# A change to a kernel

A Trainium2 kernel in raw Bass. Each change is traced through the code before it is run; then its result is given, and at the end why.

## The inputs

From the reference program:

~~~python
kernel_name = 'mk_prb_d2_jaxref_r8_4d9aff'
~~~

The reference program's inputs, by name, type and shape:

~~~text
L0_attn_x: float32 [4, 1024, 256]
L0_attn_w_dq: float32 [256, 96]
L0_attn_g_q: float32 [96]
L0_attn_w_uq: float32 [96, 3072]
L0_attn_w_dkv: float32 [256, 64]
L0_attn_w_kr: float32 [256, 64]
L0_attn_g_kv: float32 [64]
L0_attn_w_uk: float32 [64, 2048]
L0_attn_w_uv: float32 [64, 2048]
L0_attn_w_o: float32 [2048, 256]
L0_ffn_W0: float32 [1024, 256]
L0_ffn_bias0: float32 [1024]
L0_ffn_W1: float32 [256, 1024]
L0_ffn_bias1: float32 [256]
L1_attn_W_q: float32 [256, 256]
L1_attn_W_kv: float32 [256, 256]
L1_attn_W_o: float32 [256, 256]
L1_ffn_gate_w: float32 [256, 768]
L1_ffn_up_w: float32 [256, 768]
L1_ffn_down_w: float32 [768, 256]
L1_ffn_gate_scale: float32 [768]
L1_ffn_up_scale: float32 [768]
L1_ffn_down_scale: float32 [256]
~~~

## The kernel

This version passes the check below. Parts that the changes do not touch are left out, as marked.

~~~python
from contextlib import ExitStack
import concourse.bass as bass
from concourse import mybir
F32 = mybir.dt.float32
F16 = mybir.dt.float16
BF16 = mybir.dt.bfloat16
U32 = mybir.dt.uint32
ALU = mybir.AluOpType
ACT = mybir.ActivationFunctionType
AX_X = mybir.AxisListType.X
P = 128
HALF = 512
# ... lines 13 to 17 left out
def two_layer_kernel(nc, a, out):
    B, S, D = a["x"].shape
    T = S // P
    QL, KL, ROPE = 96, 64, 64
    LAT = QL + KL + ROPE
    NP = a["w_pe"].shape[1]
# ... lines 24 to 27 left out
    NF1 = F1 // P
    DC = D // P
    STEPS = 2 * T
    TASKS = 3 * T
    LAST = NP // 2 - 1
    with ExitStack() as ctx:
# ... lines 34 to 37 left out
        ps = ctx.enter_context(nc.psum_tensor("ps", [P, 8, HALF], F32))
# ... lines 39 to 46 left out
        cos_t = sb("cos_t", [P, T, 32], F32)
        sin_t = sb("sin_t", [P, T, 32], F32)
        gq = sb("gq", [QL, 1], F32)
        ge = sb("ge", [P, 1], F32)
        go = sb("go", [P, 1], F32)
# ... lines 52 to 54 left out
        gate_s = sb("gate_s", [P, NF1], F32)
        up_s = sb("up_s", [P, NF1], F32)
        down_s = sb("down_s", [P, D], F32)
        eps = sb("eps", [P, 3], F32)
        wlat_h, wlat_l = (sb(f"wlat_{x}", [P, DC, LAT], F16) for x in "hl")
        wq_h, wq_l = (sb(f"wq_{x}", [QL, NP, 3, P], F16) for x in "hl")
# ... lines 61 to 66 left out
        up_w = sb("up_w", [P, DC, F1], F16)
        down_w = sb("down_w", [P, NF1, D], F16)
        xb = sb("xb", [P, T, D], F32)
        xT_h, xT_l = (sb(f"xT_{x}", [P, DC, S], F16) for x in "hl")
        qT_h, qT_l = (sb(f"qT_{x}", [QL, S], F16) for x in "hl")
        kTe_h, kTe_l, kTo_h, kTo_l = (sb(f"kT{x}", [P, S], F16) for x in ("eh", "el", "oh", "ol"))
        kT_h, kT_l = [kTe_h, kTo_h], [kTe_l, kTo_l]
        v_h, v_l = (sb(f"v_{x}", [P, T, KL], F16) for x in "hl")
# ... lines 75 to 84 left out
        rr = sb("rr", [P, 2, T], F32)
# ... lines 86 to 91 left out
        reg_p = sb("reg_p", [P, 4096], F32)
# ... lines 93 to 95 left out
        reg_t = sb("reg_t", [P, 2048], F32)
# ... lines 97 to 99 left out
        s_uqT = reg_p[:, 0:1536].rearrange("p (h n) -> p h n", h=H)
        s_ukT = reg_p[:, 1536:2560].rearrange("p (h n) -> p h n", h=H)
        s_uvT = reg_p[:, 2560:3584].rearrange("p (h n) -> p h n", h=H)
        s_lat = reg_p[:, 3584:3584 + 448].rearrange("p (k n) -> p k n", k=DC)
        s_wq = reg_q[0:QL, 0:3072].rearrange("p (r j n) -> p r j n", r=NP, j=3)
# ... lines 105 to 107 left out
        s_up = reg_p[:, 0:1536]
        xb_flat = xb[:, :, :].rearrange("p t n -> p (t n)")
        s_down = xb_flat[:, 0:1536]
        s_o1 = xb_flat[:, 1536:2048].rearrange("p (k n) -> p k n", k=DC)
        s_ft = reg_t[:, 1024:1536].rearrange("p (k n) -> p k n", k=DC)
        s_gt = reg_t[:, 1536:2048].rearrange("p (k n) -> p k n", k=DC)
# ... lines 114 to 116 left out
        lat = reg_a[:, 0:T * LAT].rearrange("p (t n) -> p t n", t=T)
        kcat = reg_a[:, 1792:1792 + T * 192].rearrange("p (t n) -> p t n", t=T)
        qn = reg_a[:, 3328:3328 + T * QL].rearrange("p (t n) -> p t n", t=T)
        ropet = reg_t[:, 0:4 * T * 32].rearrange("p (j t n) -> p j t n", j=4, t=T)
# ... lines 121 to 123 left out
        prob = reg_p[:, :].rearrange("p (j n) -> p j n", j=4)
        pT_h = reg_t[:, 0:1024].bitcast(F16).rearrange("p (j n) -> p j n", j=2)
        pT_l = reg_t[:, 1024:2048].bitcast(F16).rearrange("p (j n) -> p j n", j=2)
        o_sb = reg_o[:, :].rearrange("p (t n) -> p t n", t=T)
        spec = reg_p[:, :].rearrange("p (t n) -> p t n", t=T)
# ... lines 129 to 133 left out
        fin = reg_t[:, 1024:2048].rearrange("p (j i n) -> p j i n", j=2, i=2)
        sT_h = reg_o[:, 6656:6912].bitcast(F16).rearrange("p (j k n) -> p j k n", j=2, k=2)
        sT_l = reg_o[:, 6912:7168].bitcast(F16).rearrange("p (j k n) -> p j k n", j=2, k=2)
        fT_h = reg_o[:, 0:3072].bitcast(F16).rearrange("p (f n) -> p f n", f=NF1)
        fT_l = reg_o[:, 3072:6144].bitcast(F16).rearrange("p (f n) -> p f n", f=NF1)
        N = {}
        def per_row(name, n):
            s = sem(name)
            N[id(s)] = n
            return s
# ... lines 144 to 146 left out
        in_rot = sem("in_rot")
        in_sum = sem("in_sum")
        in_up = sem("in_up")
        in_down = sem("in_down")
# ... lines 151 to 156 left out
        w_cp = sem("w_cp")
        w_hi = sem("w_hi")
        w_lo = sem("w_lo")
        w_qz = sem("w_qz")
        x_in = sem("x_in")
        xb_in = sem("xb_in")
        row_free = sem("row_free")
        stored = [sem("stored0"), sem("stored1")]
        ln = [{k: per_row(f"ln{i}_{k}", n) for k, n in
               (("stat", T), ("mv", T), ("sd", 2), ("rstd", 2), ("xn", T), ("tr", 4), ("hi", 4), ("lo", 4))}
              for i in range(2)]
        lat_mm = per_row("lat_mm", T)
        lat_ev = per_row("lat_ev", T)
# ... lines 170 to 175 stand in the diff
        kq_tr = per_row("kq_tr", 6)
        kq_hi = per_row("kq_hi", 6)
        kq_lo = per_row("kq_lo", 6)
        q_mm = per_row("q_mm", 6 * NP)
        q_ev = per_row("q_ev", 6 * NP)
        q_add = per_row("q_add", 4 * NP)
        q_hi = per_row("q_hi", 4 * NP)
        q_lo = per_row("q_lo", 4 * NP)
        qk_done = per_row("qk_done", STEPS * NP)
        max_done = per_row("max_done", STEPS * NP)
        exp_done = per_row("exp_done", STEPS * NP)
        pt_ready = per_row("pt_ready", TASKS * NP)
        pt_hi = per_row("pt_hi", TASKS * NP)
# ... lines 189 to 210 left out
        g_mm = per_row("g_mm", 2 * NF1)
        u_mm = per_row("u_mm", 2 * NF1)
        g_act = per_row("g_act", 2 * NF1)
        fz_done = per_row("fz_done", 2 * NF1)
        f_hi = per_row("f_hi", 2 * NF1)
        f_lo = per_row("f_lo", 2 * NF1)
# ... lines 217 to 224 left out
        def wait(eng, s, b, n):
            eng.wait_ge(s, b * N[id(s)] + n)
        def bank(i, n=HALF):
            return ps[:, i, 0:n]
        ORDER = [T - 1 - k // 2 if k % 2 == 0 else k // 2 for k in range(T)]
        def step_of(s):
            i = ORDER[s % T]
            return s % STEPS // T, i, 1 + (i >= T // 2)
        def o_slot(i):
            return {0: 0, 1: 1, T - 2: 2, T - 1: 3}.get(i, i - 2)
        def tasks_before(s):
            return 3 * (s // 2) + 2 * (s % 2)
        def first(dp):
            return isinstance(dp, int) and dp == 0
        def last(dp):
# ... lines 240 to 252 stand in the diff
        @block.sync
        def _(sp):
            def load(done, *pairs):
                for dst, src in pairs:
                    sp.dma_start(dst, src).then_inc(done, 16)
            def flat_k(w, k):
                return w.rearrange("p (k n) -> p k n", k=k)
            def by_rows(w):
                return w.rearrange("(k p) n -> p k n", p=P)
            load(in_gate, (flat_k(s_gate, DC), by_rows(a["gate_w"])))
            load(in_small, (ident[:, :], a["consts"][0]), (s_mask, a["consts"][3]), (s_lat, a["w_lat"]),
                 (gq[:, :], a["g_q"]), (gkv[0:KL, :], a["g_kv"]), (gkv[KL:P, :], a["g_kv"]))
            sp.wait_ge(w_const, 1)
            load(in_small, (ge[0:KL, :], a["g_kv"]), (go[KL:P, :], a["g_kv"]))
            load(x_in, (xn, a["x"][0].rearrange("(t p) n -> p t n", p=P)))
# ... lines 268 to 286 stand in the diff
                    sp.wait_ge(row_free, b * T + t + 2)
                    sp.dma_start(out[b, t * P:(t + 1) * P, :], outb[:, t % 2, :]).then_inc(stored[t % 2], 16)
                for s in stored:
                    sp.wait_ge(s, b * (16 * T // 2) + 16 * T // 2)
            with sp.Fori(0, B - 1) as b:
                wait(sp, ln[1]["tr"], b, 4)
                load(x_in, (xn, a["x"][b + 1].rearrange("(t p) n -> p t n", p=P)))
                store(b)
                load(xb_in, (xb[:, :, :], a["x"][b + 1].rearrange("(t p) n -> p t n", p=P)))
            store(B - 1)
        @block.tensor
        def _(pe):
            def product3(o, l_h, l_l, r_h, r_l, start=True, stop=True):
# ... lines 300 to 302 left out
            def fold_queries():
                pe.wait_ge(in_query, 16 * 5)
                for h in range(H):
                    mm = nc.tensor.matmul(ps[0:QL, h // 8, h % 8 * 64:h % 8 * 64 + 64], s_uqT[:, h, :], s_ukT[:, h, :],
# ... lines 307 to 332 left out
            def turn(b, L, g):
                wait(pe, L["xn"], b, 2 * g + 2)
                if g >= 2:
                    wait(pe, L["lo"], b, g - 1)
                for k in range(DC):
                    for j in range(2):
                        tr = nc.tensor.transpose(ps[:, 2 + g % 2, 256 * k + P * j:256 * k + P * j + P],
                                                 xn[:, 2 * g + j, k * P:(k + 1) * P], ident[:, :])
                tr.then_inc(L["tr"], 1)
            def latent(b, t):
                wait(pe, ln[0]["lo"], b, 4 if t < 2 else t // 2 + 1)
                if t >= 2:
                    wait(pe, lat_ev, b, t - 1)
                for k in range(DC):
                    tt = slice(t * P, (t + 1) * P)
                    mm = product3(bank(2 + t % 2, LAT), xT_h[:, k, tt], xT_l[:, k, tt], wlat_h[:, k, :],
# ... lines 349 to 359 stand in the diff
                tr.then_inc(kq_tr, 1)
            def query(b, pair, j, where):
                half, r = j // 3, (2, 0, 1)[j % 3]
                hs = slice(HALF * half, HALF * half + HALF)
                product3(bank(where), wq_h[:, pair, r, :], wq_l[:, pair, r, :], qT_h[:, hs], qT_l[:, hs]).then_inc(q_mm, 1)
# ... lines 365 to 372 stand in the diff
                for c in range(banks):
                    w = min((i + 1) * P - c * HALF, HALF)
                    o = ps[:, 2 * (s % 2) + c, 0:w]
                    k_h, k_l = kT_h[head][:, c * HALF:c * HALF + w], kT_l[head][:, c * HALF:c * HALF + w]
                    mm = product3(o, l_h, l_l, k_h, k_l, stop=(c < banks - 1))
                    if c == banks - 1:
                        mm = nc.tensor.matmul(o[:, w - P:w], identb[:, :], maskb[:, :], start=False, stop=True)
                mm.then_inc(qk_done, 1)
            def turn_probs(b, dp, s):
                head, i, banks = step_of(s)
                wait(pe, exp_done, b, dp * 2 * STEPS + s + 1)
                for c in range(banks):
                    n = tasks_before(s) + c
# ... lines 386 to 391 left out
            def values(b, dp, s):
                head, i, banks = step_of(s)
# ... lines 394 to 397 left out
                o = ps[:, 6, slot * KL:(slot + 1) * KL]
# ... lines 399 to 402 left out
            def double_pair(b, dp):
                for s in range(2 * STEPS):
# ... lines 405 to 409 left out
                    if j is not None and not (last(dp) and r == 1):
                        wait(pe, q_ev, b, dp * 12 + 6 * r + 6 + j)
                        query(b, 2 * dp + r + 1, j, 7)
# ... lines 413 to 422 left out
            def project(b, t):
# ... lines 424 to 426 left out
                for r in range(NP):
                    rs_ = slice(r * P, (r + 1) * P)
# ... lines 429 to 431 left out
            def hidden(b, n):
# ... lines 433 to 435 left out
                for k in range(DC):
                    for w in (w0_h, w0_l):
                        mm = nc.tensor.matmul(bank(4 + n % 2), w[:, k, f * P:(f + 1) * P],
                                              xT_h[:, k, half * HALF:(half + 1) * HALF],
# ... lines 440 to 452 left out
            def spectra(b, t):
                wait(pe, ln[1]["lo"], b, t // 2 + 1)
                if t >= 2:
                    wait(pe, sp_sq, b, t - 1)
                for k in range(DC):
                    tt = slice(t * P, (t + 1) * P)
                    mm = product3(bank(4 + t % 2), xT_h[:, k, tt], xT_l[:, k, tt], wsp_h[:, k, :], wsp_l[:, k, :],
                                  start=(k == 0), stop=(k == DC - 1))
                mm.then_inc(sp_mm, 1)
            def gate_up(b, n):
                half, f = n // NF1, n % NF1
# ... lines 464 to 466 left out
                for w, at, done in ((gate_w, 0, g_mm), (up_w, 2, u_mm)):
                    for k in range(DC):
                        for x in (xT_h, xT_l):
                            mm = nc.tensor.matmul(bank(at + n % 2), w[:, k, f * P:(f + 1) * P],
                                                  x[:, k, half * HALF:(half + 1) * HALF],
# ... lines 472 to 491 left out
            def outputs(b, t):
                wait(pe, yt_lo, b, t + 1)
                wait(pe, f_lo, b, 2 * NF1)
# ... lines 495 to 499 left out
                for f in range(NF1):
                    for x in (fT_h, fT_l):
                        mm = nc.tensor.matmul(ps[:, t % 2, D:2 * D], x[:, f, t * P:(t + 1) * P], down_w[:, f, :],
                                              start=(f == 0 and x is fT_h), stop=(f == NF1 - 1 and x is fT_l))
                mm.then_inc(l1_mm, 1)
            def first_query(b, j):
                wait(pe, kq_lo, b, min(j + 5, 6))
                if j >= 2:
                    wait(pe, q_ev, b, j - 1)
                query(b, 0, j, 2 + j % 2)
            def ahead(b, items):
                for kind, n in items:
                    if kind == "turn":
                        turn(b, ln[0], n)
                    elif kind == "latent":
# ... lines 515 to 521 stand in the diff
                with pe.Fori(1, LAST) as dp:
                    double_pair(b, dp)
                double_pair(b, LAST)
                for s in range(2 * STEPS, 2 * STEPS + 4):
                    if s < 2 * STEPS + 3:
                        turn_probs(b, LAST, s - 3)
                    values(b, LAST, s - 4)
                wait(pe, o_done, b, NP * STEPS // 4)
                turn_out(b, 0)
                for t in range(T):
                    hidden(b, 2 * t)
                    hidden(b, 2 * t + 1)
                    if t + 1 < T:
# ... lines 535 to 538 left out
                turn(b, ln[1], 0)
                turn(b, ln[1], 1)
                feed_out(b, T - 2)
                feed_out(b, T - 1)
                for t in range(T):
                    spectra(b, t)
                    if t == 2 or t == 3:
                        turn(b, ln[1], t)
                for n in range(2 * NF1):
                    gate_up(b, n)
                for t in range(T + 2):
# ... lines 550 to 553 left out
                    if t >= 2:
                        if following:
                            ahead(b + 1, AHEAD[t][0])
                        outputs(b, t - 2)
                        if following:
                            ahead(b + 1, AHEAD[t][1])
                if following:
# ... lines 561 to 563 left out
            for g in range(4):
                turn(0, ln[0], g)
            fold_queries()
            pe.wait_ge(w_lo, 1)
            for t in range(T):
                latent(0, t)
            for n in range(6):
                turn_latent(0, n)
# ... lines 572 to 583 left out
        def _(act):
            def copy(o, i, **kw):
                return nc.scalar.activation(o, i, ACT.Copy, **kw)
            def fold_queries():
                act.wait_ge(in_query, 16 * 5)
                act.wait_ge(w_mm, 1)
                for e in range(2):
                    src = ps[0:QL, 0:2, :].rearrange("p c (r e n) -> p (c r) e n", e=2, n=64)[:, :, e, :]
                    copy(s_wq[:, :, e, 64 * e:64 * e + 64], src).then_inc(w_cp, 1)
# ... lines 593 to 606 left out
            def roots(b, L, half):
                wait(act, L["mv"], b, 4 * half + 4)
                hs = slice(4 * half, 4 * half + 4)
                nc.scalar.activation(sd[:, hs], mv[:, hs, 1], ACT.Sqrt, bias=eps[:, 0:1]).then_inc(L["sd"], 1)
            def turned(b, L, g):
                wait(act, L["tr"], b, g + 1)
                copy(xT_h[:, :, 256 * g:256 * g + 256], ps[:, 2 + g % 2, :].rearrange("p (k n) -> p k n", k=DC)).then_inc(L["hi"], 1)
            def latent(b, t):
                wait(act, lat_mm, b, t + 1)
                src = bank(2 + t % 2)
                nc.scalar.activation(qn[:, t, :], src[:, 0:QL], ACT.Square, accum_out=ss[:, 0, t:t + 1])
                nc.scalar.activation(kcat[:, t, 0:KL], src[:, QL:QL + KL], ACT.Square, accum_out=ss[:, 1, t:t + 1])
                copy(lat[:, t, :], src[:, 0:LAT]).then_inc(lat_ev, 1)
                if t == T - 1:
                    wait(act, lat_ev, b, T)
                    nc.scalar.activation(rs[:, 0, :], ss[:, 0, :], ACT.Sqrt, bias=eps[:, 1:2], scale=1.0 / QL)
                    nc.scalar.activation(rs[:, 1, :], ss[:, 1, :], ACT.Sqrt, bias=eps[:, 1:2], scale=1.0 / KL).then_inc(lat_sd, 1)
            def turn_latent(b, n):
                if n == 0:
# ... lines 626 to 635 stand in the diff
            def query_hi(b, before, r, i):
                half, e = i // 2, i % 2
                wait(act, q_add, b, before + i + 1)
                copy(QT[:, r, e, 0, half * HALF:(half + 1) * HALF], qt[1 + e][:, half, :]).then_inc(q_hi, 1)
            def exponent(b, dp, s):
                head, i, banks = step_of(s)
                wait(act, max_done, b, dp * 2 * STEPS + s + 1)
                if not (first(dp) and s < 4):
                    wait(act, pt_ready, b, dp * 2 * TASKS + tasks_before(s - 3))
                if s % 4 == 0 and not (first(dp) and s < STEPS):
                    wait(act, o_done, b, dp * 2 * (STEPS // 4) + s // 4 - STEPS // 4 + 1)
                w = (i + 1) * P
                sum_slot = s % STEPS // 4 * 4 + o_slot(i)
# ... lines 649 to 651 left out
            def probs_hi(b, dp, s):
                head, i, banks = step_of(s)
                if not (first(dp) and s < 2):
                    wait(act, pv_done, b, dp * 2 * STEPS + s - 1)
                for c in range(banks):
                    n = tasks_before(s) + c
                    w = min((i + 1) * P - c * HALF, HALF)
                    wait(act, pt_ready, b, dp * 2 * TASKS + n + 1)
                    copy(pT_h[:, s % 2, c * HALF:c * HALF + w], bank(3 + n % 3, w)).then_inc(pt_hi, 1)
# ... lines 661 to 669 left out
            def out_hi(b, t):
                for c in range(2):
# ... lines 672 to 674 left out
                    copy(pT_h[:, t % 2, c * HALF:(c + 1) * HALF], bank(2 * (t % 2) + c)).then_inc(ot_hi, 1)
            def gelu(b, n):
                half, f = n // NF0, n % NF0
                wait(act, ff_mm, b, n + 1)
                nc.scalar.activation(dT[:, f, half * HALF:(half + 1) * HALF], bank(4 + n % 2), ACT.Gelu,
                                     bias=bias0[:, f:f + 1], scale=1 / WUP).then_inc(ff_act, 1)
            def ahead(b, items):
                for kind, n in items:
                    if kind == "turn":
                        turned(b, ln[0], n)
                    elif kind == "latent":
                        latent(b, n)
                    elif kind == "turn_latent":
                        turn_latent(b, n)
            def row(b, following):
# ... lines 690 to 719 left out
                for n in range(2 * NF1 + 1):
                    if n < 2 * NF1:
                        f = n % NF1
# ... lines 723 to 726 left out
                    if n:
                        half, f = (n - 1) // NF1, (n - 1) % NF1
                        wait(act, fz_done, b, n)
                        copy(fT_h[:, f, half * HALF:(half + 1) * HALF], fz[:, (n - 1) % 2, :]).then_inc(f_hi, 1)
                if following:
                    for half in range(2):
                        roots(b + 1, ln[0], half)
                for t in range(1, T + 2):
# ... lines 735 to 740 left out
                    if following and t in AHEAD:
                        ahead(b + 1, AHEAD[t][0] + AHEAD[t][1])
                if following:
# ... lines 744 to 752 left out
            for t in range(T):
                latent(0, t)
            for n in range(6):
                turn_latent(0, n)
# ... lines 757 to 763 left out
        def _(dve):
            tt, ts, stt = nc.vector.tensor_tensor, nc.vector.tensor_scalar, nc.vector.scalar_tensor_tensor
            nc.vector.memset(ge[:, :], 1.0)
            nc.vector.memset(go[:, :], 1.0).then_inc(w_const, 1)
# ... lines 768 to 770 left out
            ts(gq[:, :], gq[:, :], WUP, None, ALU.mult).then_inc(w_const, 1)
            ts(gkv[:, :], gkv[:, :], WUP, None, ALU.mult).then_inc(w_const, 1)
            nc.vector.tensor_copy(identb[:, :], ident[:, :]).then_inc(w_cast, 1)
            nc.vector.tensor_copy(maskb[:, :], s_mask).then_inc(w_cast, 1)
            def round_float8(w, o, m, before):
                n = before * ROUND
                def done(ins):
                    nonlocal n
                    n += 1
                    ins.then_inc(w_qz, 1)
                    dve.wait_ge(w_qz, n)
                o = o[:, :, :].rearrange("p k n -> p (k n)")
                for c in range(2):
                    cs = slice(c * CHUNK, (c + 1) * CHUNK)
                    w_ = w[:, cs]
                    done(ts(m.bitcast(U32), w_.bitcast(U32), 0x7F800000, None, ALU.bitwise_and))
                    done(ts(m, m, 2.0 ** -6, 1.5 * 2.0 ** 20, ALU.max, ALU.mult))
                    done(tt(w_, w_, m, ALU.add))
                    done(tt(w_, w_, m, ALU.subtract))
                    done(tt(m, w_, w_, ALU.mult))
                    done(ts(m, m, 448.0 ** 2, 3e38, ALU.is_gt, ALU.mult))
                    done(ts(m, m, 3e38, 0.0, ALU.mult, ALU.mult))
                    done(tt(o[:, cs], w_, m, ALU.add))
            def split_weights(before, *parts):
                for n, (o, src, scale, h) in enumerate(parts):
                    dve.wait_ge(w_hi, before + n + 1)
                    stt(out=o, in0=src, scalar=scale, in1=h, op0=ALU.mult, op1=ALU.subtract).then_inc(w_lo, 1)
            def stats(b, L, t):
                src = xn if L is ln[0] else xb
                nc.vector.bn_stats(bnst[:, t, :], src[:, t, :]).then_inc(L["stat"], 1)
# ... lines 801 to 804 left out
            def normalise(b, L, half):
                src = xn if L is ln[0] else xb
                wait(dve, L["sd"], b, half + 1)
                hs = slice(4 * half, 4 * half + 4)
                nc.vector.reciprocal(rstd[:, hs], sd[:, hs]).then_inc(L["rstd"], 1)
                wait(dve, L["rstd"], b, half + 1)
                for t in range(4 * half, 4 * half + 4):
                    ts(xn[:, t, :], src[:, t, :], mv[:, t, 0:1], rstd[:, t:t + 1], ALU.subtract, ALU.mult).then_inc(L["xn"], 1)
            def turned_lo(b, L, g):
                wait(dve, L["hi"], b, g + 1)
                gs_ = slice(256 * g, 256 * g + 256)
                tt(xT_l[:, :, gs_], ps[:, 2 + g % 2, :].rearrange("p (k n) -> p k n", k=DC), xT_h[:, :, gs_],
                   ALU.subtract).then_inc(L["lo"], 1)
# ... lines 818 to 846 stand in the diff
                half = j // 3
                wait(dve, q_mm, b, before + j + 1)
                if j % 3 == 0 and lo_before is not None:
                    wait(dve, q_lo, b, lo_before + 2 * half + 2)
                table = (st, ct_e, ct_o)[j % 3]
                tt(qt[j % 3][:, half, :], bank(where), table[:, half * HALF:(half + 1) * HALF], ALU.mult).then_inc(q_ev, 1)
            def maxima(b, dp, s):
                head, i, banks = step_of(s)
                wait(dve, qk_done, b, dp * 2 * STEPS + s + 1)
                w = (i + 1) * P
                nc.vector.tensor_reduce(negmax[:, s % STEPS:s % STEPS + 1],
                                        ps[:, 2 * (s % 2):2 * (s % 2) + banks, :].rearrange("p c n -> p (c n)")[:, 0:w],
                                        AX_X, ALU.max, negate=True).then_inc(max_done, 1)
            def probs_lo(b, dp, s):
                head, i, banks = step_of(s)
                for c in range(banks):
                    n = tasks_before(s) + c
                    w = min((i + 1) * P - c * HALF, HALF)
                    wait(dve, pt_hi, b, dp * 2 * TASKS + n + 1)
                    cs = slice(c * HALF, c * HALF + w)
                    tt(pT_l[:, s % 2, cs], bank(3 + n % 3, w), pT_h[:, s % 2, cs], ALU.subtract).then_inc(pt_lo, 1)
# ... lines 868 to 870 left out
            def out_ev(b, dp, s):
                head, i, banks = step_of(s)
# ... lines 873 to 875 left out
                col = (2 * dp + r) * P + KL * head
                near = slice(1, 3) if 2 <= i < T - 2 else slice(0, 4, 3)
                tt(o_sb.rearrange("p (g v) n -> p g v n", v=2)[:, near, :, bass.ds(col, KL)],
                   bank(6, 4 * KL).rearrange("p (g v n) -> p g v n", g=2, v=2),
                   rinv[:, s // 4 % 2, :].rearrange("p (g v) -> p g v", v=2).unsqueeze(3).broadcast_to([P, 2, 2, KL]),
                   ALU.mult).then_inc(o_done, 1)
# ... lines 882 to 888 left out
                    if not (first(dp) and s < 3):
                        probs_lo(b, dp, s - 3)
                    if s % 4 == 2 and not (first(dp) and s < 6):
                        sums(b, dp, s - 3)
                    j, r = Q_AT.get(s % STEPS), s // STEPS
                    if j is not None and not (last(dp) and r == 1):
                        query_ev(b, dp * 12 + 6 * r + 6, j, 7, dp * 8 + 4 * r)
            def out_lo(b, t):
                for c in range(2):
                    wait(dve, ot_hi, b, 2 * t + c + 1)
                    cs = slice(c * HALF, (c + 1) * HALF)
                    tt(pT_l[:, t % 2, cs], bank(2 * (t % 2) + c), pT_h[:, t % 2, cs], ALU.subtract).then_inc(ot_lo, 1)
            def ahead(b, items):
# ... lines 902 to 910 stand in the diff
            def row(b, following):
                double_pair(b, 0)
                with dve.Fori(1, LAST) as dp:
                    double_pair(b, dp)
                double_pair(b, LAST)
                probs_lo(b, LAST, 2 * STEPS - 3)
                probs_lo(b, LAST, 2 * STEPS - 2)
                probs_lo(b, LAST, 2 * STEPS - 1)
                sums(b, LAST, 2 * STEPS - 1)
                out_ev(b, LAST, 2 * STEPS - 1)
                out_lo(b, 0)
                dve.wait_ge(xb_in, b * 16 + 16)
                for t in range(T):
# ... lines 924 to 926 left out
                    stt(out=xb[:, t, :], in0=bank(6 + t % 2, D), scalar=1 / WUP, in1=xb[:, t, :], op0=ALU.mult,
                        op1=ALU.add).then_inc(op_add, 1)
                for t in range(T):
# ... lines 930 to 932 left out
                    stt(out=e16[:, t % 2, :], in0=bank(t % 2, D), scalar=1 / WUP, in1=bias1[:, :], op0=ALU.mult,
                        op1=ALU.add).then_inc(fe_ev, 1)
                    wait(dve, fe_ev, b, t + 1)
                    tt(xb[:, t, :], xb[:, t, :], e16[:, t % 2, :], ALU.add).then_inc(fe_add, 1)
# ... lines 937 to 945 left out
                for t in range(T):
# ... lines 947 to 949 left out
                    nc.vector.tensor_reduce(ss2[:, t, :].rearrange("p (j h) -> p j h", j=2),
                                            sq[:, t % 2, :].rearrange("p (j c h) -> p j h c", j=2, h=16),
                                            AX_X, ALU.add).then_inc(sp_ss, 1)
                wait(dve, sp_sd, b, 1)
                nc.vector.reciprocal(rr2[:, :, :], rs2[:, :, :]).then_inc(sp_rr, 1)
                for n in range(2 * NF1 + 1):
                    if n < 2 * NF1:
                        f = n % NF1
                        wait(dve, g_act, b, n + 1)
                        wait(dve, u_mm, b, n + 1)
                        if n >= 2:
                            wait(dve, f_lo, b, n - 1)
                        stt(out=fz[:, n % 2, :], in0=bank(2 + n % 2), scalar=up_s[:, f:f + 1], in1=sil[:, n % 2, :],
                            op0=ALU.mult, op1=ALU.mult).then_inc(fz_done, 1)
                    if n:
                        half, f = (n - 1) // NF1, (n - 1) % NF1
# ... lines 966 to 973 stand in the diff
                            stats(b + 1, ln[0], t)
                        if t >= 1:
                            means(b + 1, ln[0], t - 1)
                for t in range(T + 2):
                    if t < T:
                        wait(dve, cs_mm, b, t + 1)
                        if t >= 2:
                            wait(dve, yt_tr, b, t - 1)
                            wait(dve, cs_y, b, 2 * t - 2)
                        c_ps = bank(4 + t % 2, D)
                        tt(prod[:, t % 2, :], spec[:, t, 0:D], c_ps, ALU.mult)
                        tt(cross[:, t % 2, 0, :], spec[:, t, 32:144], c_ps[:, 144:256], ALU.mult)
                        tt(cross[:, t % 2, 1, :], spec[:, t, 144:256], c_ps[:, 32:144], ALU.mult).then_inc(cs_m, 1)
                    if 1 <= t <= T:
                        wait(dve, yt_hi, b, t)
                        tt(sT_l[:, (t - 1) % 2, :, :], ps[:, 6 + (t - 1) % 2, 0:D].rearrange("p (k n) -> p k n", k=DC),
                           sT_h[:, (t - 1) % 2, :, :], ALU.subtract).then_inc(yt_lo, 1)
                    if following and t < 2:
                        normalise(b + 1, ln[0], t)
                    if following and t in AHEAD:
                        ahead(b + 1, AHEAD[t][0])
                    if t >= 2:
# ... lines 996 to 999 left out
                        tt(fin[:, u % 2, 0, :], ps[:, u % 2, D:2 * D], down_s[:, :], ALU.mult)
                        stt(out=fin[:, u % 2, 1, :], in0=bank(u % 2, D), scalar=1 / WO1UP, in1=xb[:, u, :], op0=ALU.mult,
                            op1=ALU.add).then_inc(l1_ev, 1)
                    if following and t in AHEAD:
                        ahead(b + 1, AHEAD[t][1])
            dve.wait_ge(in_gate, 16)
            round_float8(s_gate, gate_w, reg_a[:, 1536:1536 + CHUNK], 0)
            dve.wait_ge(x_in, 16)
            for t in range(T):
                stats(0, ln[0], t)
            for t in range(T):
                means(0, ln[0], t)
            for half in range(2):
                normalise(0, ln[0], half)
            split_weights(0, (wlat_l[:, :, :], s_lat, WUP, wlat_h[:, :, :]))
            for g in range(4):
# ... lines 1016 to 1031 stand in the diff
            split_weights(2, (wsp_l[:, :, :], ps[:, 4:6, :], 1.0, wsp_h[:, :, :]),
                          (wo1_l[:, :, :], ps[:, 6, :].rearrange("p (k n) -> p k n", k=DC), WO1UP, wo1_h[:, :, :]),
                          (w0_l[:, :, :], s_w0, WUP, w0_h[:, :, :]), (w1_l[:, :, :], s_w1, WUP, w1_h[:, :, :]),
                          (wb_l[:, 0:2, :], ps[:, 7, :].rearrange("p (r n) -> p r n", r=2), gkv[:, 0:1], wb_h[:, 0:2, :]),
                          (wb_l[:, 2:8, :], ps[:, 0:3, :].rearrange("p g (r n) -> p (g r) n", r=2), gkv[:, 0:1],
                           wb_h[:, 2:8, :]))
            dve.wait_ge(w_lo, 8)
            nc.vector.memset(eps[:, 2:3], 0.0).then_inc(w_lo, 1)
            dve.wait_ge(w_lo, 9)
            nc.vector.memset(tick[:, 0:1], 0.0).then_inc(row_free, 1)
            with dve.Fori(0, B - 1) as b:
                row(b, True)
            row(B - 1, False)
        @block.gpsimd
        def _(pool):
            tt = nc.gpsimd.tensor_tensor
            def pair_queries(b, pair, r, half, fresh=False):
                if not fresh:
                    wait(pool, q_lo, b, pair * 4 + 2 * half)
                for e in range(2):
                    wait(pool, q_ev, b, pair * 6 + 3 * half + 2 + e)
                    if e:
                        wait(pool, q_add, b, pair * 4 + 2 * half + 1)
                    rows = slice(64, 128) if e == 0 else slice(0, 64)
                    tt(qt[1 + e][rows, half, :], qt[1 + e][rows, half, :], qt[0][rows, half, :],
                       ALU.add).then_inc(q_add, 1)
                wait(pool, q_add, b, pair * 4 + 2 * half + 2)
                for e in range(2):
# ... lines 1060 to 1065 stand in the diff
                        for half in range(2):
                            pair_queries(b, 2 * dp + 1 + k, 1 - k, half)
                for half in range(2):
                    pair_queries(b, NP - 1, 1, half)
                wait(pool, sp_rr, b, 1)
                for t in range(T):
                    v = spec[:, t, :].rearrange("p (j c h) -> p j c h", j=2, h=16)
                    for j in range(2):
                        ins = tt(v[:, j], v[:, j], rr2[:, t, 16 * j:16 * j + 16].unsqueeze(1).broadcast_to([P, 16, 16]), ALU.mult)
                    ins.then_inc(sp_n, 1)
                    wait(pool, sp_n, b, t + 1)
                    if 1 <= t < T - 1:
                        before = spec[:, 0, D:2 * D] if t == 1 else run[:, t, :]
                        if t >= 2:
                            wait(pool, sp_run, b, t - 1)
                        tt(run[:, t + 1, :], before, spec[:, t, D:2 * D], ALU.add).then_inc(sp_run, 1)
                for t in range(T + 2):
                    if t < T:
                        wait(pool, cs_m, b, t + 1)
                        p_ = prod[:, t % 2, :]
                        tt(p_[:, 32:144], p_[:, 32:144], p_[:, 144:256], ALU.subtract).then_inc(cs_y, 1)
                        wait(pool, cs_y, b, 2 * t + 1)
                        tt(p_[:, 144:256], cross[:, t % 2, 0, :], cross[:, t % 2, 1, :], ALU.add).then_inc(cs_y, 1)
                    if t >= 2:
                        u = t - 2
                        wait(pool, l1_ev, b, u + 1)
# ... lines 1092 to 1103 stand in the diff
                row(b, True)
            row(B - 1, False)
_OUT = ((4, 1024, 256), "float32")
def _layout(i):
    import numpy as np
    H, NOPE, ROPE, VD, S, HD = 16, 128, 64, 128, 1024, 16
    c = np.ascontiguousarray
    w_uq = np.asarray(i["L0_attn_w_uq"]).reshape(96, H, NOPE + ROPE)
    pe = w_uq[:, :, NOPE:]
    swapped = np.concatenate([pe[:, :, 32:], pe[:, :, :32]], axis=2)
    w_pe = np.stack([pe[:, 0::2], pe[:, 1::2], swapped[:, 1::2], swapped[:, 0::2]], axis=2)
    lat = np.concatenate([i["L0_attn_w_dq"], i["L0_attn_w_dkv"], i["L0_attn_w_kr"]], axis=1)
    d = {
# ... lines 1117 to 1122 left out
        "w_lat": lat.reshape(2, 128, 224).transpose(1, 0, 2),
# ... lines 1124 to 1128 left out
        "gate_w": i["L1_ffn_gate_w"], "up_w": i["L1_ffn_up_w"], "down_w": i["L1_ffn_down_w"],
# ... lines 1130 to 1164 left out
def kernel(**inputs):
# ... lines 1166 to 1170 left out
    aps = {n: nc.dram_tensor(f"in_{n}", v.shape, _mybir.dt.from_np(v.dtype), kind="ExternalInput").ap()
           for n, v in arrays.items()}
    out = nc.dram_tensor("out_x", _OUT[0], _mybir.dt.float32, kind="ExternalOutput").ap()
# ... lines 1174 to 1176 left out
~~~

## The check

Each version is built for the chip and then run in the instruction-level simulator with its race detector on. The run must end, and the outputs must be finite and agree with the reference within bounds. A version can fail by a data race, a semaphore race, a deadlock, NaN or inf, wrong values, a read of memory that it has not written, or a refusal by the build. The simulator fills memory that was never written with NaN and refuses most reads of bytes that still belong to an earlier tile. The race detector takes semaphore waits and drains, with what follows from them, as order. Queue order serves between TensorE's matmuls and transposes, except in the row-tile case below; on another engine it does not order a compute instruction's write after an earlier compute instruction's read, whatever the distance. It also counts as data races, when nothing orders them, two engines on one PSUM bank and 32-partition quadrant, reads included; two matmuls from different row tiles of one tiling mode into one bank and quadrant; and two Pool instructions in which different Q7 cores both read or both write the same 16 partitions, the cores being counted from each operand's start partition. A wait on an engine's compute instruction covers its earlier compute instructions. Most reads of SBUF or PSUM bytes last written under another tensor's name are refused, padding included.

## Change 1, to the kernel above

~~~diff
--- before.py
+++ after.py
@@ -170,6 +170,7 @@
         lat_sd = per_row("lat_sd", 1)
         lat_rr = per_row("lat_rr", 1)
         rope_m = per_row("rope_m", 1)
+        k_rot = per_row("k_rot", 1)
         kq_n = per_row("kq_n", 1)
         v_hi = per_row("v_hi", 1)
         v_lo = per_row("v_lo", 1)
@@ -240,13 +241,14 @@
             return isinstance(dp, int) and dp == LAST
         Q_AT = {0: 0, 1: 1, 4: 2, 5: 3, 8: 4, 9: 5}
         QH_AT = {4: 0, 7: 1, 11: 2, 13: 3}
-        AHEAD = {2: ([("turn", 0), ("turn", 1)], []), 3: ([("turn", 2), ("turn", 3)], []),
-                 4: ([("latent", 0), ("latent", 1)], [("latent", 2), ("latent", 3)]),
-                 5: ([("latent", 4), ("latent", 5)], [("latent", 6), ("latent", 7)]),
-                 6: ([], [("turn_latent", 0), ("turn_latent", 1)]),
-                 7: ([("turn_latent", 2), ("turn_latent", 3)], [("turn_latent", 4), ("turn_latent", 5)]),
-                 8: ([("query", 0), ("query", 1)], [("query", 2), ("query", 3)]),
-                 9: ([("query", 4), ("query", 5)], [])}
+        AHEAD = {2: ([("turn", 0), ("turn", 1)], []), 3: ([("turn", 2), ("turn", 3)], [("latent", 0), ("latent", 1)]),
+                 4: ([("latent", 2), ("latent", 3)], [("latent", 4), ("latent", 5)]),
+                 5: ([("latent", 6), ("latent", 7)], [("normal", 0)]),
+                 6: ([("turn_latent", 0), ("turn_latent", 1)], [("turn_latent", 2), ("turn_latent", 3)]),
+                 7: ([("turn_latent", 4), ("turn_latent", 5)], [("query", 0), ("query", 1)]),
+                 8: ([("query", 2), ("query", 3)], [("query", 4), ("query", 5)]),
+                 9: ([], [])}
+        TURNS = [(0, 0), (1, 0), (0, 1), (0, 2), (1, 1), (1, 2)]
         CHUNK = 768
         ROUND = 8
         block = ctx.enter_context(nc.Block())
@@ -268,19 +270,19 @@
             load(in_query, (s_uqT, a["w_uqT"]), (s_ukT, a["w_ukT"]),
                  (s_wq[:, :, 0, 64:128], a["w_pe"][:, :, 0, :]), (s_wq[:, :, 1, 0:64], a["w_pe"][:, :, 1, :]),
                  (s_wq[:, :, 2, 0:128], a["w_pe"][:, :, 2:4, :].rearrange("p r j n -> p r (j n)")))
+            load(in_down, (flat_k(s_down, NF1), by_rows(a["down_w"])))
             load(in_rot, (cos_t[:, :, :], a["cs"][0]), (sin_t[:, :, :], a["cs"][1]),
                  (st[:, :], a["rot"][2]), (ct_e[:, :], a["rot"][0]), (ct_o[:, :], a["rot"][1]))
             load(in_sum, (up_s[:, :], a["up_s"]), (down_s[:, :], a["down_s"]), (gate_s[:, :], a["gate_s"]),
                  (bias0[:, :], a["bias0"]), (bias1[:, :], a["bias1"]), (tri[:, :], a["consts"][1]), (ones[:, :], a["consts"][2]))
             sp.wait_ge(w_mm, 1)
             load(in_up, (flat_k(s_up, DC), by_rows(a["up_w"])))
-            load(in_down, (flat_k(s_down, NF1), by_rows(a["down_w"])))
             load(in_spec, (s_q1, by_rows(a["W_q"])), (s_kv1, by_rows(a["W_kv"])), (s_ft, a["dftT"]),
                  (s_gt, a["idftT"]), (s_o1, by_rows(a["W_o1T"])))
             load(in_w0, (s_w0, by_rows(a["W0T"])), (s_w1, by_rows(a["W1T"])))
             load(in_out, (s_uvT, a["w_uvT"]), (s_wo, a["w_o"]))
             sp.wait_ge(w_mm, 3)
-            sp.wait_ge(w_qz, 6 * ROUND)
+            sp.wait_ge(w_qz, 4 * ROUND)
             load(xb_in, (xb[:, :, :], a["x"][0].rearrange("(t p) n -> p t n", p=P)))
             def store(b):
                 for t in range(T):
@@ -349,11 +351,14 @@
                                   wlat_l[:, k, :], start=(k == 0), stop=(k == DC - 1))
                 mm.then_inc(lat_mm, 1)
             def turn_latent(b, n):
-                wait(pe, kq_n, b, 1)
+                half, what = TURNS[n]
+                if n == 0:
+                    wait(pe, kq_n, b, 1)
+                if n == 2:
+                    wait(pe, k_rot, b, 1)
                 if n >= 2:
                     wait(pe, kq_lo, b, n - 1)
-                half = n // 3
-                src, lo, w = ((qn, 0, QL), (kcat, 0, P), (kcat, 64, P))[n % 3]
+                src, lo, w = ((qn, 0, QL), (kcat, 0, P), (kcat, 64, P))[what]
                 for i in range(4):
                     tr = nc.tensor.transpose(ps[0:w, 2 + n % 2, P * i:P * i + P],
                                              src[:, 4 * half + i, lo:lo + w], ident[:, :])
@@ -365,8 +370,8 @@
             def scores(b, dp, s):
                 head, i, banks = step_of(s)
                 r = s // STEPS
-                if s % STEPS == 0:
-                    wait(pe, q_lo, b, 8 * dp + 4 * r + 4)
+                if s % T == 0:
+                    wait(pe, q_lo, b, 8 * dp + 4 * r + 3 + head)
                 if not (first(dp) and s < 2):
                     wait(pe, exp_done, b, dp * 2 * STEPS + s - 1)
                 l_h, l_l = (QT[:, r, head, x, i * P:(i + 1) * P] for x in range(2))
@@ -515,7 +520,7 @@
                         latent(b, n)
                     elif kind == "turn_latent":
                         turn_latent(b, n)
-                    else:
+                    elif kind == "query":
                         first_query(b, n)
             def row(b, following):
                 double_pair(b, 0)
@@ -626,10 +631,11 @@
                     wait(act, kq_n, b, 1)
                     copy(v_h[:, :, :], kcat[:, :, 0:KL]).then_inc(v_hi, 1)
                 wait(act, kq_tr, b, n + 1)
-                hs = slice(HALF * (n // 3), HALF * (n // 3) + HALF)
-                if n % 3 == 0:
+                half, what = TURNS[n]
+                hs = slice(HALF * half, HALF * half + HALF)
+                if what == 0:
                     copy(qT_h[:, hs], ps[0:QL, 2 + n % 2, :]).then_inc(kq_hi, 1)
-                elif n % 3 == 1:
+                elif what == 1:
                     copy(kTe_h[:, hs], bank(2 + n % 2), scale=ge[:, 0:1]).then_inc(kq_hi, 1)
                 else:
                     copy(kTo_h[:, hs], bank(2 + n % 2), scale=go[:, 0:1]).then_inc(kq_hi, 1)
@@ -818,29 +824,21 @@
             def normal_latents(b):
                 wait(dve, lat_sd, b, 1)
                 nc.vector.reciprocal(rr[:, :, :], rs[:, :, :]).then_inc(lat_rr, 1)
-                x1, x2 = lat[:, :, QL + KL:QL + KL + 32], lat[:, :, QL + KL + 32:LAT]
-                tt(ropet[:, 0, :, :], x1, cos_t[:, :, :], ALU.mult)
-                tt(ropet[:, 1, :, :], x2, sin_t[:, :, :], ALU.mult)
-                tt(ropet[:, 2, :, :], x1, sin_t[:, :, :], ALU.mult)
-                tt(ropet[:, 3, :, :], x2, cos_t[:, :, :], ALU.mult).then_inc(rope_m, 1)
                 wait(dve, lat_rr, b, 1)
                 tt(qn, lat[:, :, 0:QL], rr[:, 0, :].unsqueeze(2).broadcast_to([P, T, QL]), ALU.mult)
                 kv_r = rr[:, 1, :].unsqueeze(2).broadcast_to([P, T, KL])
-                tt(kcat[:, :, 0:KL], lat[:, :, QL:QL + KL], kv_r, ALU.mult)
-                tt(kcat[:, :, P:P + KL], lat[:, :, QL:QL + KL], kv_r, ALU.mult)
-                wait(dve, rope_m, b, 1)
-                tt(kcat[:, :, KL:KL + 32], ropet[:, 0, :, :], ropet[:, 1, :, :], ALU.subtract)
-                tt(kcat[:, :, KL + 32:P], ropet[:, 2, :, :], ropet[:, 3, :, :], ALU.add).then_inc(kq_n, 1)
+                tt(kcat[:, :, 0:KL], lat[:, :, QL:QL + KL], kv_r, ALU.mult).then_inc(kq_n, 1)
             def turn_latent(b, j):
                 if j == 0:
                     wait(dve, v_hi, b, 1)
                     tt(v_l[:, :, :], kcat[:, :, 0:KL], v_h[:, :, :], ALU.subtract).then_inc(v_lo, 1)
                 wait(dve, kq_hi, b, j + 1)
-                hs = slice(HALF * (j // 3), HALF * (j // 3) + HALF)
-                if j % 3 == 0:
+                half, what = TURNS[j]
+                hs = slice(HALF * half, HALF * half + HALF)
+                if what == 0:
                     tt(qT_l[:, hs], ps[0:QL, 2 + j % 2, :], qT_h[:, hs], ALU.subtract).then_inc(kq_lo, 1)
                 else:
-                    g, h_, l_ = ((ge, kTe_h, kTe_l), (go, kTo_h, kTo_l))[j % 3 - 1]
+                    g, h_, l_ = ((ge, kTe_h, kTe_l), (go, kTo_h, kTo_l))[what - 1]
                     stt(out=l_[:, hs], in0=bank(2 + j % 2), scalar=g[:, 0:1], in1=h_[:, hs], op0=ALU.mult,
                         op1=ALU.subtract).then_inc(kq_lo, 1)
             def query_ev(b, before, j, where, lo_before=None):
@@ -902,9 +900,9 @@
                 for kind, n in items:
                     if kind == "turn":
                         turned_lo(b, ln[0], n)
+                    elif kind == "normal":
+                        normal_latents(b)
                     elif kind == "turn_latent":
-                        if n == 0:
-                            normal_latents(b)
                         turn_latent(b, n)
                     elif kind == "query":
                         query_ev(b, 0, n, 2 + n % 2)
@@ -966,8 +964,8 @@
                         wait(dve, f_hi, b, n)
                         hs = slice(half * HALF, (half + 1) * HALF)
                         tt(fT_l[:, f, hs], fz[:, (n - 1) % 2, :], fT_h[:, f, hs], ALU.subtract).then_inc(f_lo, 1)
-                    if following and n >= 2 * NF1 - T:
-                        t = n - (2 * NF1 - T)
+                    if following and 2 <= n <= T + 2:
+                        t = n - 2
                         if t == 0:
                             dve.wait_ge(x_in, (b + 1) * 16 + 16)
                         if t < T:
@@ -1016,16 +1014,16 @@
                 turned_lo(0, ln[0], g)
             split_weights(1, (wq_l[:, :, :, :].rearrange("p r j n -> p (r j n)"), s_wq.rearrange("p r j n -> p (r j n)"),
                               gq[:, 0:1], wq_h[:, :, :, :].rearrange("p r j n -> p (r j n)")))
-            dve.wait_ge(in_up, 16)
-            round_float8(s_up, up_w, reg_p[:, 1536:1536 + CHUNK], 2)
+            dve.wait_ge(in_down, 16)
+            round_float8(s_down, down_w, reg_t[:, 0:CHUNK], 2)
             dve.wait_ge(in_rot, 16 * 5)
             normal_latents(0)
             for n in range(6):
                 turn_latent(0, n)
             for j in range(6):
                 query_ev(0, 0, j, 2 + j % 2)
-            dve.wait_ge(in_down, 16)
-            round_float8(s_down, down_w, reg_p[:, 1536:1536 + CHUNK], 4)
+            dve.wait_ge(in_up, 16)
+            round_float8(s_up, up_w, reg_p[:, 1536:1536 + CHUNK], 4)
             dve.wait_ge(in_sum, 16 * 7)
             ts(up_s[:, :], up_s[:, :], FDOWN, None, ALU.mult).then_inc(w_cast, 1)
             ts(down_s[:, :], down_s[:, :], 1 / FDOWN, None, ALU.mult).then_inc(w_cast, 1)
@@ -1060,6 +1058,18 @@
                     wait(pool, q_hi, b, pair * 4 + 2 * half + e + 1)
                     hs = slice(half * HALF, (half + 1) * HALF)
                     tt(QT[:, r, e, 1, hs], qt[1 + e][:, half, :], QT[:, r, e, 0, hs], ALU.subtract).then_inc(q_lo, 1)
+            def rotate_keys(b):
+                wait(pool, lat_ev, b, T)
+                x1, x2 = lat[:, :, QL + KL:QL + KL + 32], lat[:, :, QL + KL + 32:LAT]
+                tt(ropet[:, 0, :, :], x1, cos_t[:, :, :], ALU.mult)
+                tt(ropet[:, 1, :, :], x2, sin_t[:, :, :], ALU.mult)
+                tt(ropet[:, 2, :, :], x1, sin_t[:, :, :], ALU.mult)
+                tt(ropet[:, 3, :, :], x2, cos_t[:, :, :], ALU.mult).then_inc(rope_m, 1)
+                wait(pool, lat_rr, b, 1)
+                tt(kcat[:, :, P:P + KL], lat[:, :, QL:QL + KL], rr[:, 1, :].unsqueeze(2).broadcast_to([P, T, KL]), ALU.mult)
+                wait(pool, rope_m, b, 1)
+                tt(kcat[:, :, KL:KL + 32], ropet[:, 0, :, :], ropet[:, 1, :, :], ALU.subtract)
+                tt(kcat[:, :, KL + 32:P], ropet[:, 2, :, :], ropet[:, 3, :, :], ALU.add).then_inc(k_rot, 1)
             def row(b, following):
                 with pool.Fori(0, LAST) as dp:
                     for k in range(2):
@@ -1092,12 +1102,17 @@
                         if u >= 2:
                             pool.wait_ge(stored[u % 2], b * (16 * T // 2) + 16 * (u // 2))
                         tt(outb[:, u % 2, :], fin[:, u % 2, 0, :], fin[:, u % 2, 1, :], ALU.add).then_inc(row_free, 1)
+                    if following and t == 5:
+                        rotate_keys(b + 1)
                     if following and t == T:
                         pool.wait_ge(row_free, b * T + T)
                         pair_queries(b + 1, 0, 0, 0)
                 if following:
                     pool.wait_ge(row_free, b * T + T + 1)
                     pair_queries(b + 1, 0, 0, 1)
+            pool.wait_ge(in_rot, 16 * 5)
+            pool.wait_ge(w_qz, 4 * ROUND)
+            rotate_keys(0)
             for half in range(2):
                 pair_queries(0, 0, 0, half, fresh=(half == 0))
             with pool.Fori(0, B - 1) as b:
~~~

### Trace

1. Hunks in order.
- A semaphore `k_rot` is added, one per row.
- `AHEAD` is rescheduled, a "normal" item added, and `TURNS` reorders the latent turns.
- sync: `in_down` loads earlier; the `xb_in` load waits for `w_qz` 4*ROUND instead of 6*ROUND.
- tensor: `turn_latent` uses `TURNS` and waits `k_rot` at n == 2; `scores` waits `q_lo` per head; `else` becomes `elif`.
- scalar: `turn_latent` follows `TURNS`.
- vector: rope and the second kcat copy leave `normal_latents`; "normal" is its own item; stats move from n = 4..12 to n = 2..10; down is rounded before up, with scratch `reg_t[:, 0:CHUNK]`.
- gpsimd: `rotate_keys` is added, at t == 5 and in the prologue.

2. Rounding counts. One `round_float8` gives 2 chunks x 8 = 16 increments. gate ends at 16, down (before = 2) at 32, up (before = 4) at 48. `w_qz` 4*ROUND = 32 is therefore the end of down. The xb load overwrites `s_down` in xb only after its last read. `s_o1`, the other view of xb, is still behind `sp.wait_ge(w_mm, 3)`; its reader's increment is left out, but that wait is unchanged.

3. The earlier `in_down` load writes xb columns 0 to 1535. Could something staged there still be needed? The two printed views are `s_down` and `s_o1` (1536:2048), the latter loaded later on the same queue to disjoint columns. The places of `s_gate` and `s_mask` are left out, so no overlap is shown. `s_up` still loads after `w_mm` 1, which covers fold reads of `s_uqT` and `s_ukT`; its scratch `reg_p` 1536:2304 is used after `in_up`.

4. Scratch `reg_t[:, 0:768]` overlaps `ropet` (`reg_t` 0:1024, since 4*8*32 = 1024). Can Pool write `ropet` while DVE still rounds? Pool runs `pool.wait_ge(w_qz, 4 * ROUND)` before `rotate_keys(0)`, so it cannot. `s_ft` and `s_gt` start at 1024 and 1536. A DVE read in that space issued before the gate rounding would be covered by the `w_qz` waits of the gate rounding.

5. `rotate_keys` operands. All are SBUF and start at partition 0 over 128 partitions, so each Q7 core keeps its own 16 partitions. Broadcast `tensor_tensor` on Pool already occurs with `rr2`. The Trainium skill says consecutive Pool instructions are no barrier between cores; `wait(pool, rope_m, b, 1)` separates the products from their use anyway. `lat` is written before `lat_ev` 8; `rr` before `lat_rr` 1; cos and sin before `in_rot` 80. Each read has a writer and a wait.

6. kcat writers. DVE writes columns 0:64, signalled by `kq_n`; Pool writes 128:192 and 64:128, signalled by `k_rot` on the last. ACT's Square scratch is 0:64 and precedes `lat_sd`, which DVE waits for. The regions are disjoint. PE reads qn for n = 0, 1 under `kq_n`, then kcat 0:128 at n = 2 after both waits, and kcat 64:192 at n = 3. A wait on `k_rot` covers the earlier Pool instructions, so all 192 columns are written. ACT's `v_h` copy and DVE's `v_l` read only 0:64.

7. Does Pool overwrite data still being read in the next row? `pT_h` shares `reg_t` 0:1024. Pool waits `lat_ev` 8, which follows `lat_mm`, and PE issued the projections reading `pT_h` before those matmuls; the Trainium skill states that matmuls complete in program order. In the other direction, ACT's next write of lat and DVE's next write of rr follow `k_rot` through PE's turn, `kq_tr` and `kq_hi`. `ropet` gets its next `pT_h` writes after the same chain. Closed.

8. TURNS and banks 2 and 3. n = 0..5 gives q half 0, q half 1, even 0, odd 0, even 1, odd 1. PE, ACT and DVE use the same tuple. At n = 0 bank 2 was last read by ACT latent 6, before `lat_sd` and so `kq_n`. For n >= 2, `kq_lo` n-1 frees the bank. `first_query` j = 0 needs `kq_lo` 5 (bank 2 freed by turn 4, qT half 0 complete), j = 1 needs 6.

9. Latents moved to t = 3. PE latent(0) waits `lo` 4, produced by DVE's first item list at t = 3, so banks 2 and 3 are evacuated. Latents 2 to 7 wait `lat_ev` t-1. Tail outputs use banks 0 and 1, c_ps 4 and 5, yt 6 and 7.

10. Deadlock through the new order, t = 5: PE issues latent 6, 7, then outputs(3). ACT evacuates and gives `lat_sd`. DVE evacuates u = 3, then runs `normal_latents`. Pool does cs(5), adds u = 3, and waits `lat_ev` and `lat_rr`; neither needs Pool's t = 6. At t = 6 PE does turns 0, 1, outputs(4), then waits `k_rot`, given by Pool at t = 5. DVE at t = 7 waits `cs_y` 12, issued by Pool at the start of t = 5. At t = 7 turns 4, 5 precede queries 0, 1 on PE and DVE alike. At t = 8 Pool's half 0 needs `q_ev` up to 3, met by DVE at t = 8, and ACT's `q_hi`; the ACT lines are left out, but they did not depend on query items in `ahead`. No cycle.

11. `scores` wait. `q_lo` order within a pair is (half 0, e0), (half 0, e1), (half 1, e0), (half 1, e1). Head 0 needs the third and head 1 the fourth: 3 + head, retested at s % 8 == 0. For s = 0, is bank 1 free, now that queries end at t = 8 and DVE reads u = 7 at t = 9? The third `q_lo` belongs to half 1, issued after `pool.wait_ge(row_free, b * T + T + 1)`; `row_free` starts at 1, so this includes u = 7, hence `l1_ev` 8. For s = 1 bank 2: half 1 passes `q_add` 4, whose e = 1 needs `q_ev` 6. Both closed.

12. Stats at n = 2..10: with NF1 = 6 the loop runs n to 12, so stats t = 0..7 and means to t - 1 = 7 at n = 10 all run. `x_in` for row b+1 depends only on `ln[1]["tr"]` 4, already passed on PE. mv's readers from layer 1 finished before this loop.

13. `qt` is now written at the end of t = 7, before the last yt step, and lat from t = 3. Where `qt`, prod, cross and run live is left out; a shared region could be a race, but none is printed.

14. Forecast: no fault follows from the printed lines. The riskiest new access is Pool's write of `ropet` over `reg_t` scratch and `pT_h`, closed by `pool.wait_ge(w_qz, 4 * ROUND)` and `wait(pool, lat_ev, b, T)`. A hidden alias leaves a data race as the main remaining risk. The version is expected to pass.

Verdict before the run: it passes the check (chance of passing: 80 in 100).

### Result

The version passed the check.

## Why change 1 passed

A near version failed with a data race:

~~~text
RaceCondition: Single-core race (core 0)
WRITE(reg_t) without proper synchronization with prior op WRITE(reg_t) which is DVE instruction #69, but this WRITE is only synchronized with DVE instructions through #63.
Prior Instruction I-12721 : DVE TensorTensor wait:S[w_qz]>=20 out=[dt.float32@reg_t_set:[[2048, 128], [1, 768]]] in=[dt.float32@xb_set:[[2048, 128], [1, 768]], dt.float32@xb_set:[[2048, 128], [1, 768]]] op=AluOpType.mult  update:S[w_qz]++1
Current Instruction I-16256 :  PL TensorTensor wait:S[lat_ev]>=8 out=[dt.float32@reg_t_set:[[2048, 128], [1, 256]]] in=[dt.float32@reg_a_set+160:[[4096, 128], [224, 8], [1, 32]], dt.float32@cos_t_set:[[256, 128], [1, 256]]] op=AluOpType.mult 
~~~

From that version to this one:

~~~diff
--- before.py
+++ after.py
@@ -1112,4 +1112,5 @@
                     pair_queries(b + 1, 0, 0, 1)
             pool.wait_ge(in_rot, 16 * 5)
+            pool.wait_ge(w_qz, 4 * ROUND)
             rotate_keys(0)
             for half in range(2):
~~~

The easiest place to break is `reg_t` in the prologue. The change gives DVE's rounding of `s_down` the scratch `reg_t[:, 0:CHUNK]`, 768 columns, while `rotate_keys(0)` on Pool writes `ropet`, which starts at column 0 of the same tensor. Inside `rotate_keys`, `wait(pool, lat_ev, b, T)` leads back through PE and ACT only to DVE's `turned_lo` work, which precedes the rounding, so it orders nothing about the scratch.

The near version lacked `pool.wait_ge(w_qz, 4 * ROUND)`. Its message pairs a DVE multiply of xb by itself into 768 columns of `reg_t`, carrying `w_qz` >= 20, with Pool's first product, 256 columns, waiting only `lat_ev` >= 8. Gate takes increments 1 to 16, so that multiply is the 21st, the fifth operation of down's first chunk. "Only synchronized with DVE instructions through #63" likely means the last `turned_lo`.

With the added line Pool waits for 32 = 4 * 8, the end of both down chunks, so every scratch access is finished. The rule is the check's: semaphore waits, with what follows from them, are order. Later rows do no rounding.

On a chip. No chip run of this version is shown, and a pass in the simulator leaves that open.

The trace in hindsight. The forecast was right. Step 4 decided it: it found the `reg_t` overlap of 0:768 with 0:1024 and closed it with `pool.wait_ge(w_qz, 4 * ROUND)`; step 2 had counted 32 as the end of down. The pass settles, for the simulator, the aliases that steps 3 and 13 left open (the places of `s_gate`, `s_mask`, `qt`, prod, cross and run). Step 10 rested on left-out ACT lines, and step 2 on a left-out reader of `s_o1`.

To carry over. When work moves to another engine and a scratch buffer moves in the same change, compare their column ranges and check that the new engine's waits, with what follows from them, cover the scratch user up to its last use (here by a wait on its own semaphore, `w_qz`); a wait on the data's producer may not reach it.
